# A change to a kernel

A Trainium2 kernel in Tile for eight cores. Each change is traced through the code before it is run; then its result is given, and at the end why.

## The inputs

From the reference program:

~~~python
kernel_name = 'mk_macaron_d2_jaxref_r8_62f761'
~~~

The reference program's inputs, by name, type and shape, before any split over the cores:

~~~text
L0_attn_x: bfloat16 [4, 512, 128]
L0_attn_qkv_w: bfloat16 [3072, 128]
L0_attn_out_w: bfloat16 [128, 1024]
L0_attn_bias_p: bfloat16 [16, 1, 1]
L0_attn_bias_a: bfloat16 [16, 1, 1]
L0_attn_rope_freqs: bfloat16 [32]
L0_ffn_gate_w: bfloat16 [32, 128]
L0_ffn_gate_b: bfloat16 [32]
L0_ffn_w1: bfloat16 [32, 129, 512]
L0_ffn_w2: bfloat16 [32, 513, 128]
L1_attn_Wq: bfloat16 [128, 128]
L1_attn_Wk: bfloat16 [128, 128]
L1_attn_Wv: bfloat16 [128, 128]
L1_attn_Wo: bfloat16 [128, 128]
L1_ffn_w_gate: bfloat16 [352, 128]
L1_ffn_w_up: bfloat16 [352, 128]
L1_ffn_w_down: bfloat16 [128, 352]
~~~

## The kernel

This version passes the check below. Parts that the changes do not touch are left out, as marked.

~~~python
import numpy as np
import concourse.bass as bass
from concourse.replica_groups import get_hbm_peer
from concourse import mybir
BF = mybir.dt.bfloat16
F32 = mybir.dt.float32
FR = mybir.dt.float32r
F16 = mybir.dt.float16
I32 = mybir.dt.int32
A = mybir.AluOpType
AF = mybir.ActivationFunctionType
AX = mybir.AxisListType
G = [list(range(8))]
EPS = 1e-5
MAGIC = 1.5 * 2.0**22
RTIE = 1.0 + 2.0**-21
def input_shard_spec():
    e8 = ("core_a", "core_b", "hbm")
    return {
        "L0_attn_x": (("core_a", "core_b"), None, None),
        "L0_attn_out_w": (None, "hbm"),
        "L0_attn_bias_p": ("hbm", None, None),
# ... lines 23 to 63 left out
def kernel(tc, ins, outs):
    nc = tc.nc
    out = outs[0]
    V, S, T, P = nc.vector, nc.scalar, nc.tensor, nc.gpsimd
# ... lines 68 to 75 left out
    with contextlib.ExitStack() as es:
        cp = es.enter_context(tc.sbuf_pool(name="const", bufs=1))
        wp = es.enter_context(tc.sbuf_pool(name="work", bufs=1))
# ... lines 79 to 81 left out
        def ct(shape, dt, name):
            return cp.tile(shape, dt, name=name)
        mmc = [0]
        def mm_tile(name="mm", dt=F32, slot=None):
            if slot is None:
                slot = mmc[0] % 2
                mmc[0] += 1
            return ps_mm.tile([128, 512 if dt == F32 else 1024], dt, name=name, tag="mm%d" % slot)
        def acc_pair(name):
            return [ps_acc.tile([128, 512], F32, name=name + str(i), tag="acc%d" % i) for i in range(2)]
        def act_tables(set_id, ap):
            S.add_instruction(
                mybir.InstLoadActFuncSet(
                    act_func_set_id=set_id, name=nc.get_next_instruction_name(),
                    ins=[S.lower_ap(ap)], outs=[S.lower_ap(ap)],
                )
            )
        ET = mybir.EngineType
        es.enter_context(tc.manual_schedule(engines={ET.PE, ET.Activation, ET.DVE, ET.Pool}))
        fillers = []
        def F(n=1):
            for _ in range(n):
                if fillers:
                    fillers.pop(0)()
        pos = ct([128, 512], F32, "pos")
        P.iota(pos[:], [[1, 512]], base=0, channel_multiplier=0, allow_small_or_imprecise_dtypes=True)
        dist = wp.tile([128, 896], F32, name="dist", tag="ee", bufs=3)
# ... lines 109 to 121 left out
        for i in range(4):
            nc.sync.dma_start(out=frb[32 * i : 32 * i + 32, :], in_=ins["L0_attn_rope_freqs"][:].unsqueeze(1))
        w1 = ins["L0_ffn_w1"]
        w2 = ins["L0_ffn_w2"]
# ... lines 126 to 186 left out
        Lt = wp.tile([128, 8, 896], F32, name="Lt", tag="lt")
        Et = wp.tile([128, 8, 512], F32, name="Et", tag="every")
        VH = ct([128, 4, 8, 128], FR, "VH")
# ... lines 190 to 192 left out
        ang = wp.tile([128, 512], F32, name="ang", tag="ta", bufs=2)
        nn = wp.tile([128, 512], F32, name="nn", tag="tb", bufs=2)
        RB = 1.5 * 2.0**23
        C1 = 6.28125
        C2 = float(2 * np.pi - C1)
        PI = 3.1415925
        ropes = [
            lambda: V.tensor_copy(frq[:], frb[:]),
            lambda: V.tensor_scalar(ang[:], pos[:], frq[:, 0:1], None, A.mult),
            lambda: V.tensor_scalar(nn[:], ang[:], float(1 / (2 * np.pi)), RB, A.mult, A.add),
            lambda: V.tensor_scalar(nn[:], nn[:], RB, None, A.subtract),
            lambda: V.scalar_tensor_tensor(ang[:], nn[:], -C1, ang[:], A.mult, A.add),
            lambda: V.scalar_tensor_tensor(ang[:], nn[:], -C2, ang[:], A.mult, A.add),
            lambda: V.tensor_scalar(nn[:], ang[:], float(np.pi / 2), float(-2 * np.pi), A.is_gt, A.mult),
            lambda: V.scalar_tensor_tensor(nn[:], ang[:], float(np.pi / 2), nn[:], A.add, A.add),
            lambda: V.tensor_scalar(ang[:], ang[:], PI, -PI, A.min, A.max),
            lambda: V.tensor_scalar(nn[:], nn[:], PI, -PI, A.min, A.max),
        ]
        def R(n):
            for _ in range(n):
                if ropes:
                    ropes.pop(0)()
        def sines():
            act_tables(9, hg6[:])
            S.activation(cosT[:], nn[:], AF.Sin)
            S.activation(sinT[:], ang[:], AF.Sin)
            P.tensor_scalar(sinT[:], sinT[:], cst[:, 256:257], None, A.mult)
        def bias_tables(h0, h1):
            for h in range(h0, h1):
                S.activation(Lt[:, h, :], dist[:], AF.Ln, scale=pac[:, 1, h : h + 1], bias=1.0)
        def bias_factors(h0, h1):
            for h in range(h0, h1):
                S.activation(Et[:, h, :], Lt[:, h, 256:768], AF.Exp, scale=pac[:, 2, h : h + 1])
        def w_transposes(j):
            ps = ps_sc.tile([128, 2048], BF, name="wtp", tag="sc")
            for t in range(4):
                T.transpose(ps[:, t * 128 : t * 128 + 128], wqkv[:, j, t, :] if j < 3 else owb[:, t, :], identb[:])
            if j == 3:
                V.tensor_copy(owT[:].rearrange("p t d -> p (t d)"), ps[:, 0:512])
                return
            V.tensor_copy(wT[:, j, :], ps[:, 0:512])
            if j < 2:
                src = wT[:, j, :].rearrange("p (h two f) -> p h two f", two=2, f=32)
                dst = wR[:, j, :].rearrange("p (h two f) -> p h two f", two=2, f=32)
                P.tensor_copy(dst[:, :, 0, :], src[:, :, 1, :])
                P.tensor_copy(dst[:, :, 1, :], src[:, :, 0, :])
        gs = ct([128, 2], F32, "gs")
        g2 = ct([128, 2], F32, "g2")
        uns = ct([128, 1], F32, "uns")
        unsi = ct([128, 1], I32, "unsi")
        safe8 = ct([128, 1], F32, "safe8")
        def gram(j):
            gp = ps_sc.tile([128, 2, 512], F32, name="gram", tag="sc")[:, 0, :]
            for t in range(4):
                w_ = wT[:, j, t * 128 : t * 128 + 128]
                T.matmul(gp[:, t * 128 : t * 128 + 128], w_, w_, start=True, stop=True)
            gj = wp.tile([128, 512], F32, name="gj", tag="pt", bufs=4)
            S.activation(gj[:], gp, AF.Square, accum_out=gs[:, j : j + 1])
        def gram_flag():
            gp = ps_sc.tile([128, 2, 512], F32, name="gram", tag="sc")[:, 0, :]
            T.matmul(gp[:, 0:2], onesf[:], gs[:], start=True, stop=True)
            V.tensor_copy(g2[:], gp[:, 0:2])
            V.tensor_scalar(uns[:], g2[:, 0:1], g2[:, 1:2], float(30.0**4 / 2.0**16), A.mult, A.is_ge)
            V.tensor_copy(unsi[:], uns[:])
            V.tensor_scalar(safe8[:], uns[:], -0.125, 0.125, A.mult, A.add)
        def bias_params():
            V.tensor_scalar(pac[:, 0:2, :], pa[:], 0.01, None, A.max)
            V.tensor_scalar(pac[:, 2, :], pac[:, 0, :], -1.0, None, A.mult)
            V.tensor_scalar(pac[:, 0, :], pac[:, 0, :], -8.0, None, A.mult)
        x32 = ct([128, 4, 128], F32, "x32")
        V.tensor_copy(x32[:], xb[:])
        def layernorm(x, nt, xn, during=None):
            st = wp.tile([128, nt, 6], F32, name="lnst", tag="lnst")
            mv = wp.tile([128, nt, 2], F32, name="lnmv", tag="lnmv")
            for t in range(nt):
                V.bn_stats(st[:, t, :], x[:, t, :])
            for t in range(nt):
                V.bn_aggr(mv[:, t, :], st[:, t, :])
            rs = wp.tile([128, nt], F32, name="lnrs", tag="lnrs")
            S.activation(rs[:], mv[:, :, 1], AF.Ln, bias=epsc[:, 0:1])
            S.activation(rs[:], rs[:], AF.Exp, scale=-0.5)
            if during:
                during()
            for t in range(nt):
                V.tensor_scalar(xn[:, t, :], x[:, t, :], mv[:, t, 0:1], rs[:, t : t + 1], A.subtract, A.mult)
        def transpose_split(xn, nt, xh, xl):
            ps = mm_tile("xT")
            for t in range(nt):
                T.transpose(ps[:, t * 128 : t * 128 + 128], xn[:, t, :], ident)
            S.copy(xh, ps[:, 0 : nt * 128])
            V.tensor_tensor(xl, ps[:, 0 : nt * 128], xh, A.subtract)
        def transpose_hi(xn, nt, xh):
            ps = mm_tile("xT", slot=1)
            for t in range(nt):
                T.transpose(ps[:, t * 128 : t * 128 + 128], xn[:, t, :], ident)
            S.copy(xh, ps[:, 0 : nt * 128])
            return ps
        def warm_up(n, wu=None):
            if wu is None:
                wu = acc_pair("warm")[0][:]
            for i in range(n):
                T.matmul(wu, wT[:, 0, 0:128], wT[:, i % 3, :], start=True, stop=True)
        def quant(x, nb, np_, dst, floor, tag, xn=None, c=None, gate=None):
            am = wp.tile([np_, nb], F32, name="qam", tag=tag + "am")
            V.tensor_reduce(am[:], x, AX.X, A.max, apply_absolute_value=True)
            yield
            sc = wp.tile([np_, nb], F32, name="qsc", tag=tag + "sc")
            V.tensor_scalar(sc[:], am[:], 1.0 / 6.0, floor, A.mult, A.max)
            yield
            rs = wp.tile([np_, nb], F32, name="qrs", tag=tag + "rs")
            V.tensor_scalar(rs[:], sc[:], RTIE, None, A.mult)
            yield
            V.reciprocal(rs[:], rs[:])
            if gate:
                gate(rs)
            yield
            V.tensor_tensor(xn, x, rs[:].unsqueeze(2).to_broadcast([np_, nb, 16]), A.mult)
            yield
            V.tensor_scalar(c.bitcast(I32), xn.bitcast(I32), 0x7F800000, None, A.bitwise_and)
            yield
            V.tensor_scalar(c, c, 1.0, MAGIC, A.max, A.mult)
            yield
            V.tensor_tensor(xn, xn, c, A.add)
            yield
            V.tensor_tensor(xn, xn, c, A.subtract)
            yield
            V.tensor_tensor(dst, xn, sc[:].unsqueeze(2).to_broadcast([np_, nb, 16]), A.mult)
            yield
        bg = [iter(())]
        def B(n):
            for _ in range(n):
                next(bg[0], None)
        gwT = ct([128, 64], BF, "gwT")
        def prep_gate():
            ps = mm_tile("gwps", BF)
            T.transpose(ps[:, 0:32], gwb[:], identb[0:32, 0:32])
            V.tensor_copy(gwT[:].rearrange("p (l e) -> p l e", l=2), ps[:, 0:32].unsqueeze(1).to_broadcast([128, 2, 32]))
        def moe(xn, xh, xl, idx):
            lg = mm_tile("lg")
            T.matmul(lg[0:64, :], gwT[:], xh, start=True, stop=False)
            T.matmul(lg[0:64, :], gwT[:], xl, start=False, stop=True)
            F()
            v8 = wp.tile([64, 8], F32, name="v8", tag="v8")
            V.max(v8[:], lg[0:64, :])
            nm = wp.tile([64, 1], F32, name="nm", tag="nm")
            V.tensor_scalar(nm[:], v8[:, 0:1], -1.0, None, A.mult)
            ex = wp.tile([64, 512], F32, name="ex", tag="av0", bufs=2)[:]
            sm = wp.tile([64, 1], F32, name="sm", tag="sm")
            S.activation(ex, lg[0:64, :], AF.Exp, bias=nm[:, 0:1], accum_out=sm[:])
            mk = wp.tile([64, 512], F32, name="mk", tag="mk")
            V.tensor_scalar(mk[:], lg[0:64, :], v8[:, 7:8], None, A.is_ge)
            F()
            rs = wp.tile([64, 1], F32, name="mrs", tag="mrs")
            V.reciprocal(rs[:], sm[:])
            M = wp.tile([64, 512], F32, name="M", tag="M")
            V.scalar_tensor_tensor(M[:], ex, rs[:, 0:1], mk[:], A.mult, A.mult)
            R(1)
            mt = mm_tile("mt")
            for t in range(4):
                T.transpose(mt[:, t * 32 : t * 32 + 32], M[0:32, t * 128 : t * 128 + 128], ident[0:32, 0:32])
            MT = wp.tile([128, 4, 32], F32, name="MT", tag="MT")
            V.tensor_copy(MT[:].rearrange("p t e -> p (t e)"), mt[:, 0:128])
            F()
            mg = mm_tile("mg")
            for t in range(4):
                T.matmul(mg[:, 0:32], xn[:, t, :], MT[:, t, :], start=(t == 0), stop=(t == 3))
            ms = wp.tile([128, 8, 4], F32, name="ms", tag="ms")
            V.tensor_copy(ms[:].rearrange("p a b -> p (a b)"), mg[:, 0:32])
            mr = wp.tile([128, 8, 4], F32, name="mr", tag="mr")
            with tc.collective(replica_groups=G, shared_outs=[mr[:]], sems=1, alternate_barrier_sems=True) as cc:
                inc = cc.remote_dma_broadcast_einops(mr[:], ms[:], remote_sem=cc.sems[0], rearrange="R P S F -> S P R F")
                F(2)
                hp = mm_tile("hp")
                for ec in range(16):
                    T.matmul(
                        hp[:, ec * 16 : ec * 16 + 16], b1sb[:, ec // 4, (ec % 4) * 128 : (ec % 4) * 128 + 128], onesz[:],
                        start=(ec == 0), stop=False, skip_group_check=True,
                    )
                cc.wait_inc(cc.sems[0], inc, acquire=[mr[:]])
            mhl = wp.tile([128, 4, 2, 8], F16, name="mhl", tag="mhl")
            mre = mr[:].rearrange("p r e -> p e r")
            V.tensor_copy(mhl[:, :, 0, :], mre)
            V.tensor_tensor(mhl[:, :, 1, :], mre, mhl[:, :, 0, :], A.subtract)
            for ec in range(16):
                e, c = ec // 4, ec % 4
                T.matmul(
                    hp[:, ec * 16 : ec * 16 + 16], w1sb[:, e, c * 128 : c * 128 + 128],
                    mhl[:, e].rearrange("p a b -> p (a b)"), start=False, stop=(ec == 15), skip_group_check=True,
                )
            B(4)
            hs = wp.tile([128, 16, 8], F32, name="hs", tag="hs")
            V.tensor_reduce(hs[:], hp[:, 0:256].rearrange("p (a l r) -> p a r l", l=2, r=8), AX.X, A.add)
            hg = wp.tile([128, 16, 8], F32, name="hg", tag="hg")
            S.activation(hg[:], hs[:], AF.Gelu)
            F()
            act_tables(6, hg6[0:1, 0:1])
            B(2)
            hh = wp.tile([128, 16, 2, 8], F16, name="hh", tag="hh")
            V.tensor_copy(hh[:, :, 0, :], hg[:])
            V.tensor_tensor(hh[:, :, 1, :], hg[:], hh[:, :, 0, :], A.subtract)
            F()
            osb = wp.tile([16, 512], F32, name="osb", tag="mk")
            for e in range(4):
                if e % 2 == 0:
                    op = mm_tile("op", slot=e // 2)
                    T.matmul(
                        op[0:16, 0:256], onesz[:], b2sb[:, e : e + 2].rearrange("o e d -> o (e d)"),
                        start=True, stop=False, skip_group_check=True,
                    )
                for c in range(4):
                    T.matmul(
                        op[0:16, e % 2 * 128 : e % 2 * 128 + 128], hh[:, e * 4 + c].rearrange("p l r -> p (l r)"), w2sb[:, e, c, :],
                        start=False, stop=(e % 2 == 1 and c == 3), skip_group_check=True,
                    )
                if e % 2:
                    V.tensor_copy(osb[:, 256 * (e // 2) : 256 * (e // 2) + 256], op[0:16, 0:256])
            oall = wp.tile([64, 128], F32, name="oall", tag="oall")
            with tc.collective(replica_groups=G, shared_outs=[oall[:]], sems=1, alternate_barrier_sems=True) as cc:
                inc = 0
                for l in range(2):
                    inc += cc.remote_dma_broadcast_einops(
                        oall[32 * l : 32 * l + 32, :], osb[8 * l : 8 * l + 8, :], remote_sem=cc.sems[0],
                        rearrange="R S (e d) -> S (R e) d", sizes={"e": 4},
                    )
                B(3)
                F(2)
                cc.wait_inc(cc.sems[0], inc, acquire=[oall[:]])
            return M, oall
        wall = ct([128, 8, 152], F32, "wall")
        wsrc = ct([128, 152], F32, "wsrc")
        def blocks(ap):
            return ap.rearrange("p (b s) -> p b s", s=16)
        def prep_weights():
            wa = wp.tile([128, 2, 512], F32, name="wa", tag="pt", bufs=4)
# ... lines 427 to 429 left out
            V.memset(wsrc[:], 0.0)
            yield
            yield from quant(blocks(wf), 16, 96, blocks(wz), 1e-12, "w", blocks(wn), blocks(wc))
            ps = ps_sc.tile([128, 2, 512], F32, name="wgp", tag="sc")[:, 0, :]
            T.transpose(ps[:, 0:44], wz[0:44, 0:128], ident[0:44, 0:44])
            T.transpose(ps[:, 44:88], wz[0:44, 128:256], ident[0:44, 0:44])
            T.transpose(ps[0:88, 88:120], wz[64:96, 0:88], ident[64:96, 64:96])
            T.transpose(ps[0:88, 120:152], wz[64:96, 88:176], ident[64:96, 64:96])
            yield
            S.copy(wsrc[:, 0:88], ps[:, 0:88])
            S.copy(
                wsrc[0:88, 88:152].rearrange("p (s h o) -> p s h o", s=2, h=2),
                ps[0:88, 88:152].rearrange("p (s o h) -> p s h o", s=2, h=2),
            )
            yield
        bg[0] = prep_weights()
        xn = ct([128, 4, 128], F32, "xn")
        xh = ct([128, 512], F16, "xh")
        xl = ct([128, 512], F16, "xl")
        layernorm(x32, 4, xn)
        bias_params()
        R(1)
        prep_gate()
        transpose_split(xn, 4, xh[:], xl[:])
        bias_tables(0, 2)
        wqp = ct([128, 2, 2, 128], BF, "wqp")
# ... lines 456 to 472 left out
        def value_ones():
            for t in range(4):
                P.tensor_copy(VH[:, t, :, 64:128], onesf[:, 0:64].unsqueeze(1).to_broadcast([128, 8, 64]))
        fillers += [
            lambda: (R(1)),
# ... lines 478 to 485 left out
        ]
        M, oall = moe(xn, xh[:], xl[:], 0)
        attn1_weights()
        yp = mm_tile("yp")
        for t in range(4):
            T.matmul(yp[:, t * 128 : t * 128 + 128], M[:, t * 128 : t * 128 + 128], oall[:], start=True, stop=True)
        xf = x32[:].rearrange("p t d -> p (t d)")
        V.scalar_tensor_tensor(xf, yp[:], 0.5, xf, A.mult, A.add)
        layernorm(x32, 4, xn, lambda: B(2))
        warm_up(8)
        xps = transpose_hi(xn, 4, xh[:])
        bias_factors(2, 4)
        VL = wp.tile([128, 4, 8, 64], FR, name="VL", tag="vl8")
        def project_v(t, vp):
            T.matmul(vp, xh[:, t * 128 : t * 128 + 128], wT[:, 2, :], start=True, stop=False)
            T.matmul(vp, xl[:, t * 128 : t * 128 + 128], wT[:, 2, :], start=False, stop=True)
        def values_high(t, vp):
            S.copy(VH[:, t, :, 0:64], vp.rearrange("p (h f) -> p h f", f=64))
        def values_rest(t, vp):
            T.matmul(vp, negid[:], VH[:, t, :, 0:64], start=False, stop=True, skip_group_check=True)
        def values_low(t, vp):
            S.copy(VL[:, t], vp.rearrange("p (h f) -> p h f", f=64))
        oT = wp.tile([128, 4, 512], F32, name="oT", tag="big8")
        halves = {}
        def project_mm(pr, j, a, slot=0):
            p_ = mm_tile("qa", slot=slot)
            T.matmul(p_[:], (wT, wR)[a][:, j, pr * 128 : pr * 128 + 128], xh[:], start=True, stop=True)
            return p_
        def project_rot(p_, j, a):
            t_ = wp.tile([128, 512], F32, name="ta", tag=("ta", "tb")[a], bufs=2)
            V.tensor_tensor(t_[:], p_[:], (cosT, sinT)[a][:], A.mult)
            if a == 0:
                halves[0] = t_
                return None
            qr = wp.tile([128, 512], FR, name="qr%d" % j, tag="qr%d" % j, bufs=2)
            P.tensor_tensor(qr[:], halves[0][:], t_[:], A.add)
            return qr
        def project(pr, j):
            project_rot(project_mm(pr, j, 0), j, 0)
            return project_rot(project_mm(pr, j, 1), j, 1)
        def attn0(true_max):
# ... lines 527 to 530 left out
            def row_max(pr):
                q_, k_ = rots[pr]
                if True:
                    mrow = wp.tile([1, 2, 512], F32, name="mrow", tag="rc")
                    mcol = wp.tile([128, 2, 4], F32, name="mcol", tag="mcol")
                    for i in range(2):
                        for t in range(4):
                            sc = ps_sc.tile([128, 2, 512], F32, name="scm", tag="sc")
                            T.matmul(
                                sc[:, 0, :], q_[64 * i : 64 * i + 64, t * 128 : t * 128 + 128], k_[64 * i : 64 * i + 64, :],
                                start=True, stop=True, tile_position=(64 * i, 0),
                            )
                            zz = wp.tile([128, 2, 512], F32, name="zm", tag="ee", bufs=3)
                            V.scalar_tensor_tensor(
                                zz[:, 0, :], Lt[:, 2 * pr + i, 384 - 128 * t : 896 - 128 * t], pac[:, 0, 2 * pr + i : 2 * pr + i + 1],
                                sc[:, 0, :], A.mult, A.add,
                            )
                            V.tensor_reduce(mcol[:, i, t : t + 1], zz[:, 0, :], AX.X, A.max, negate=True)
                            mp = mm_tile("mp", slot=0)
                            T.transpose(mp[0:1, 0:128], mcol[:, i, t : t + 1], ident)
                            V.tensor_copy(mrow[:, i, t * 128 : t * 128 + 128], mp[0:1, 0:128])
                mrows[pr] = mrow
            def scores(pr, kt):
# ... lines 554 to 556 left out
                sc = ps_sc.tile([128, 2, 512], F32, name="sc", tag="sc")
                for i in range(2):
                    T.matmul(
                        sc[:, i, :], k_[64 * i : 64 * i + 64, kt * 128 : kt * 128 + 128], q_[64 * i : 64 * i + 64, :],
                        start=True, stop=not true_max, tile_position=(64 * i, 0), skip_group_check=true_max,
                    )
                    if true_max:
                        T.matmul(sc[:, i, :], onesf[0:1, :], mrows[pr][:, i, :], start=False, stop=True, skip_group_check=True)
                scs[pr, kt] = sc
            def probs(pr, kt, between=None):
                sc = scs[pr, kt]
                zz = wp.tile([128, 2, 512], F32, name="zz", tag="ee", bufs=3)
                pt = wp.tile([128, 2, 512], FR, name="pt", tag="pt", bufs=4)
                if kt == 1 and not true_max:
                    S.activation(zz[:], sc[:], AF.Exp, scale=safe8[:, 0:1])
                    P.tensor_tensor(pt[:], zz[:], Et[:, 2 * pr : 2 * pr + 2, :], A.mult)
                else:
                    for i in range(2):
                        h = 2 * pr + i
                        V.scalar_tensor_tensor(
                            zz[:, i, :], Lt[:, h, 384 - 128 * kt : 896 - 128 * kt], pac[:, 0, h : h + 1], sc[:, i, :], A.mult, A.add
                        )
                    if between:
                        between()
                    S.activation(pt[:], zz[:], AF.Exp, scale=0.125 if true_max else safe8[:, 0:1])
                return pt
            def values(pr, kt, pt, acc, first, last):
                for i in range(2):
                    h = 2 * pr + i
                    T.matmul(acc[i][:], VH[:, kt, h, :], pt[:, i, :], start=first, stop=False, skip_group_check=True)
                    T.matmul(acc[i][0:64, :], VL[:, kt, h, :], pt[:, i, :], start=False, stop=last, skip_group_check=True)
            rcs = {}
            def normalize(pr, acc):
                rc = [wp.tile([64, 2, 256], F32, name="rc", tag=("ta", "tb")[c], bufs=2) for c in range(2)]
                for c in range(2):
                    for i in range(2):
                        S.activation(rc[c][:, i, :], acc[i][64:128, 256 * c : 256 * c + 256], AF.Ln)
                for c in range(2):
                    S.activation(rc[c][:], rc[c][:], AF.Exp, scale=-1.0)
                    for i in range(2):
                        V.tensor_tensor(
                            oT[64 * i : 64 * i + 64, pr, 256 * c : 256 * c + 256],
                            acc[i][0:64, 256 * c : 256 * c + 256], rc[c][:, i, :], A.mult,
                        )
            def evacuate(pr, acc):
                av = [wp.tile([128, 512], F32, name="av", tag="av%d" % i, bufs=2) for i in range(2)]
                S.copy(av[0][:], acc[0][:])
                V.tensor_copy(av[1][:], acc[1][:])
                rcs[pr] = av
            def normalize_ln(pr):
                rc = wp.tile([64, 2, 512], F32, name="rc", tag="rc")
                for i in range(2):
                    S.activation(rc[:, i, :], rcs[pr][i][64:128], AF.Ln)
                rcs[pr] = (rcs[pr], rc)
            def normalize_sb(pr):
                av, rc = rcs[pr]
                S.activation(rc[:], rc[:], AF.Exp, scale=-1.0)
            def normalize_mul(pr):
                av, rc = rcs[pr]
                for i in range(2):
                    (V if i < pr else P).tensor_tensor(
                        oT[64 * i : 64 * i + 64, pr, :], av[i][0:64, :], rc[:, i, :], A.mult
                    )
            def out_proj(pr):
                if not yps:
                    yps.append(mm_tile("yo", slot=1))
                yp = yps[0]
                for t in range(4):
                    T.matmul(
                        yp[:, t * 128 : t * 128 + 128], oT[:, pr, t * 128 : t * 128 + 128], owT[:, pr, :],
                        start=(pr == 0 and t == 0), stop=(pr == 3), skip_group_check=True,
                    )
            if true_max:
                rots[0] = [project(0, j) for j in range(2)]
            else:
                V.tensor_tensor(xl[:], xps[:, 0:512], xh[:], A.subtract)
                rots[0] = []
                first = []
                for j in range(2):
                    p_ = ps_sc.tile([128, 2, 512], F32, name="qa0", tag="sc")
# ... lines 637 to 643 left out
                for j in range(2):
                    t_ = [wp.tile([128, 512], F32, name="ta", tag=("ta", "tb")[a], bufs=2) for a in range(2)]
                    for a in range(2):
                        V.tensor_tensor(t_[a][:], first[j][:, a, :], (cosT, sinT)[a][:], A.mult)
                    qr = wp.tile([128, 512], FR, name="qr%d" % j, tag="qr%d" % j, bufs=2)
                    (P if j == 0 else V).tensor_tensor(qr[:], t_[0][:], t_[1][:], A.add)
                    rots[0].append(qr)
                B(99)
# ... lines 652 to 656 left out
            if true_max:
                units = [(pr, kt) for pr in range(4) for kt in range(4)]
                for pr in range(4):
# ... lines 660 to 665 left out
                    if pr < 3:
                        rots[pr + 1] = [project(pr + 1, j) for j in range(2)]
            else:
                units = [(pr, kt) for pr in range(4) for kt in (1, 0, 2, 3)]
                parts = [(pr, j, a) for pr in range(1, 4) for j in range(2) for a in range(2)]
                pmm = {}
                def part_mm(k):
                    if k < 12:
                        pmm[k] = project_mm(*parts[k], slot=k % 2 if k < 7 else 0)
                def part_rot(k):
                    if k < 12:
                        pr_, j_, a_ = parts[k]
                        q_ = project_rot(pmm[k], j_, a_)
                        if a_ == 1:
                            rots.setdefault(pr_, []).append(q_)
# ... lines 681 to 687 left out
                def do_values(w):
                    pw = w // 4
                    if w % 4 == 0:
                        return
                    if w % 4 == 1:
                        accs[pw] = acc_pair("acc")
                    values(pw, units[w][1], pts[w], accs[pw], w % 4 == 1, w % 4 == 3)
                def first_values(pw):
                    values(pw, 1, pts[4 * pw], accs[pw], False, False)
# ... lines 697 to 699 left out
                    def next_first():
                        if u < 15:
                            pts[u + 1] = probs(*units[u + 1])
# ... lines 703 to 764 left out
        ysb = wp.tile([128, 512], F32, name="ysb", tag="ysb")
        flag = nc.values_load(unsi[0:1, 0:1], min_val=0, max_val=1)
        attn0(False)
        with tc.If(flag > 0):
            attn0(True)
        def pair_exchange(dst, src, during=None):
            with tc.collective(replica_groups=G, shared_outs=[dst], sems=1, alternate_barrier_sems=True) as cc:
                for arm in tc.SwitchCoreId([ET.Pool], n=128):
                    peer = get_hbm_peer(arm.pa)
                    cc.remote_dma(
                        dst, src, remote_sem=cc.sems[0], pid=peer.peer_pid, routing_id=peer.peer_routing_id,
                        dma_engine_mask=peer.peer_dma_mask,
                    )
                if during:
                    during()
                cc.wait_inc(cc.sems[0], 16, acquire=[dst])
        ypart = wp.tile([128, 512], F32, name="ypart", tag="every")
        pair_exchange(ypart[:], ysb[:], lambda: V.tensor_tensor(xf, xf, ysb[:], A.add))
        V.tensor_tensor(xf, xf, ypart[:], A.add)
        l1b = wp.tile([128, 7168], FR, name="l1b", tag="lt")
        V1 = l1b[:, 0:4096].rearrange("p (t h f) -> p t h f", t=4, f=128)
        grp = l1b[:, 4096:4608].rearrange("p (i f) -> p i f", f=128)
        pick = ct([128, 2, 192], F32, "pick")
        def attn1_pads():
            P.memset(pick[:], 0.0)
            for t in range(2):
                P.tensor_copy(pick[:, t, 64:128], ident[:, t:128:2])
            zr = wp.tile([128, 512], F32, name="zr", tag="ee", bufs=3)
            P.memset(zr[:], 0.0)
            for i in range(8):
                P.tensor_copy(l1b[:, 512 * i : 512 * i + 512], zr[:])
            b_ = V1[:, 0, 0, 64:80]
            for t in range(4):
                d_ = bass.AP(
                    tensor=b_.tensor, offset=b_.offset + 1024 * t, ap=[list(b_.ap[0]), [512, 2], [144, 4], [1, 16]]
                )
                P.tensor_copy(d_, onesf[:].rearrange("p (g i f) -> p g i f", g=2, f=16))
        layernorm(x32, 4, xn)
        transpose_split(xn, 4, xh[:], xl[:])
        M, oall = moe(xn, xh[:], xl[:], 1)
        xo = ct([128, 2, 128], F32, "xo")
        V.tensor_copy(xo[:], x32[:, bass.ds(half * 2, 2), :])
        Mo = ct([64, 256], F32, "Mo")
        V.tensor_copy(Mo[:], M[:, bass.ds(half * 256, 256)])
        yp = mm_tile("yp2")
        for t in range(2):
            T.matmul(yp[:, t * 128 : t * 128 + 128], Mo[:, t * 128 : t * 128 + 128], oall[:], start=True, stop=True)
        xof = xo[:].rearrange("p t d -> p (t d)")
        V.scalar_tensor_tensor(xof, yp[:, 0:256], 0.5, xof, A.mult, A.add)
        attn1_pads()
        xno = ct([128, 2, 128], F32, "xno")
        def together(gens, lead=0):
            for _ in range(lead):
                next(gens[0], None)
            live = list(gens)
            while live:
                for g_ in list(live):
                    if next(g_, 0) is not None:
                        live.remove(g_)
        def ffn(dst, nw, ng):
            mv, rs, gus, ths = [], [], [None] * 2, [None] * 2
            for t in range(2):
                st = wp.tile([128, 6], F32, name="lnst", tag="lnst%d" % t)
                mv.append(wp.tile([128, 2], F32, name="lnmv", tag="lnmv%d" % t))
                rs.append(wp.tile([128, 1], F32, name="lnrs", tag="lnrs%d" % t))
                V.bn_stats(st[:], xo[:, t, :])
                V.bn_aggr(mv[t][:], st[:])
                S.activation(rs[t][:], mv[t][:, 1:2], AF.Ln, bias=epsc[:, 0:1])
                S.activation(rs[t][:], rs[t][:], AF.Exp, scale=-0.5)
            act_tables(18, hg6[:])
            warm_up(nw)
            def gate_up(t):
                V.tensor_scalar(xno[:, t, :], xo[:, t, :], mv[t][:, 0:1], rs[t][:], A.subtract, A.mult)
                yield
                xw = wp.tile([128, 3, 128], F32, name="xw", tag="xw%d" % t)
                yield from quant(
                    blocks(xno[:, t, :]), 8, 128, blocks(xw[:, 2, :]), 1e-12, "x%d" % t, blocks(xw[:, 0, :]), blocks(xw[:, 1, :])
                )
                xp = mm_tile("xqT", slot=t)
                T.transpose(xp[:, 0:128], xw[:, 2, :], ident)
                xqT = wp.tile([128, 128], F32, name="xqTs", tag="xqTs%d" % t)
                S.copy(xqT[:], xp[:, 0:128])
                yield
                if t == 0:
                    yield
                gu = ps_sc.tile([128, 2, 512], F32, name="gu", tag="sc")
                for j in range(2):
                    T.matmul(gu[:, j, 0:352], xqT[:], wall[:, :, 44 * j : 44 * j + 44], start=True, stop=True)
                yield
                th = wp.tile([128, 512], F32, name="th", tag="ta", bufs=2)
                S.activation(th[:, 0:352], gu[:, 0, 0:352], AF.Silu)
                gus[t], ths[t] = gu, th
            together([gate_up(0), gate_up(1)], 1)
            act_tables(6, hg6[:])
            yps = acc_pair("ffy")
            parts = [(h_, s_, 176 * h_ + 88 * s_, 88 + 32 * s_ + 16 * h_) for h_ in range(2) for s_ in range(2)]
            def add(t):
                V.scalar_tensor_tensor(dst[t], yps[t][:, 0:128], 0.5, xo[:, t, :], A.mult, A.add)
            def gate(t, n):
                def busy(scale):
                    wu = ps_sc.tile([128, 2, 512], F32, name="warm", tag="sc")
                    T.matmul(wu[0:22, 0, 0:128], scale[:], onesf[:], start=True, stop=True)
                    warm_up(n, wu[:, 0, :])
                return busy
            def hidden(t, n):
                gu = gus[t]
                a_ = wp.tile([128, 2, 512], F32, name="ffa", tag="pt", bufs=4)
                b_ = wp.tile([128, 2, 512], F32, name="ffb", tag="pt", bufs=4)
                h, hn, hc, hq = a_[:, 0, 0:352], a_[:, 1, 0:352], b_[:, 0, 0:352], b_[:, 1, 0:352]
                V.tensor_tensor(h, ths[t][:, 0:352], gu[:, 1, 0:352], A.mult)
                yield
                yield from quant(blocks(h), 22, 128, blocks(hq), 1e-12, "h%d" % t, blocks(hn), blocks(hc), gate(t, n) if n else None)
                hp = mm_tile("hqT", slot=t)
                for c, (h_, s_, i0, o0) in enumerate(parts):
                    T.transpose(hp[0:88, c * 128 : c * 128 + 128], hq[:, i0 : i0 + 88], ident)
                hqT = wp.tile([128, 512], F32, name="hqTs", tag="tb", bufs=2)
                S.copy(hqT[0:88, :], hp[0:88, :])
                hqTs[t] = hqT
            def down(t):
                for c, (h_, s_, i0, o0) in enumerate(parts):
                    T.matmul(
                        yps[t][:, 0:128], hqTs[t][0:88, c * 128 : c * 128 + 128], wall[0:88, :, o0 : o0 + 16],
                        start=(c == 0), stop=(c == 3),
                    )
            hqTs = {}
            together([hidden(0, ng), hidden(1, 0)], 2)
            down(0)
            down(1)
            add(0)
            add(1)
        ffn([xo[:, t, :] for t in range(2)], 14, 13)
        def warm_scores(n):
            warm_up(n, ps_sc.tile([128, 2, 512], F32, name="warm", tag="sc")[:, 0, :])
        warm_scores(8)
        layernorm(xo, 2, xno)
        xhl = ct([128, 2, 256], F16, "xhl")
        transpose_split(xno, 2, xhl[:, 0, :], xhl[:, 1, :])
        warm_scores(9)
        xpart = wp.tile([128, 2, 256], F16, name="xpart", tag="every")
        def own_tokens():
            V.tensor_copy(xh[:, bass.ds(half * 256, 256)], xhl[:, 0, :])
            P.tensor_copy(xl[:, bass.ds(half * 256, 256)], xhl[:, 1, :])
        pair_exchange(xpart[:].rearrange("p l f -> p (l f)"), xhl[:].rearrange("p l f -> p (l f)"), own_tokens)
        V.tensor_copy(xh[:, bass.ds((1 - half) * 256, 256)], xpart[:, 0, :])
        S.copy(xl[:, bass.ds((1 - half) * 256, 256)], xpart[:, 1, :])
        yT = wp.tile([128, 2, 512], F32, name="yT", tag="vl8")
        qk1 = wp.tile([128, 2, 2, 512], FR, name="qk1", tag="big8")
        nmx = ct([128, 2, 2], F32, "nmx")
        un1 = ct([128, 2], F32, "un1")
        un2 = ct([128, 2], F32, "un2")
        safe1 = ct([128, 2], F32, "safe1")
        un1i = ct([128, 1], I32, "un1i")
        IR8 = float(1 / np.sqrt(8.0))
        pqs = []
        for g in range(2):
            pq = ps_sc.tile([128, 2, 512], F32, name="pq", tag="sc")
            for j in range(2):
                T.matmul(pq[:, j, :], wqp[:, j, g, :], xh[:], start=True, stop=False)
                T.matmul(pq[:, j, :], wqp[:, j, g, :], xl[:], start=False, stop=False)
                T.matmul(pq[:, j, :], augw[:, j, g, :], augp[:], start=False, stop=True)
            pqs.append(pq)
        def v1_slots(g, l):
            b_ = V1[:, 0, 4 * g, 8 * l : 8 * l + 8]
            return bass.AP(tensor=b_.tensor, offset=b_.offset, ap=[list(b_.ap[0]), [1024, 4], [144, 4], [1, 8]])
        def split(g):
            hq_ = wp.tile([128, 2, 512], FR, name="hq_", tag="pt", bufs=4)
            S.copy(hq_[:], pqs[g][:])
            sq = wp.tile([128, 2, 512], FR, name="sq", tag="pt", bufs=4)
            S.activation(sq[:], hq_[:].bitcast(F32), AF.Square)
            for j in range(2):
                V.scalar_tensor_tensor(
                    qk1[:, g, j, :], hq_[:, j, :].bitcast(F32), cst[:, 257 + j : 258 + j], pqs[g][:, j, :], A.mult, A.add
                )
            return sq
        def norm_max(g, sq, nr, j0, j1):
            for j in range(j0, j1):
                T.matmul(nr[j - j0][:], grp8[:], sq[:, j, :], start=True, stop=True)
            for j in range(j0, j1):
                V.tensor_reduce(nmx[:, g, j : j + 1], nr[j - j0][:], AX.X, A.max)
        def unsafe_a(g):
            V.tensor_tensor(un1[:, g : g + 1], nmx[:, g, 0:1], nmx[:, g, 1:2], A.mult)
            V.tensor_scalar(un1[:, g : g + 1], un1[:, g : g + 1], 8.0 * 60.0**2, None, A.is_ge)
        def unsafe_b(g):
            fp_ = mm_tile("fp", slot=0)
            T.matmul(fp_[:, 0:1], onesf[:], un1[:, g : g + 1], start=True, stop=True)
            V.tensor_scalar(safe1[:, g : g + 1], fp_[:, 0:1], 0.5, IR8, A.is_lt, A.mult)
            V.tensor_copy(un2[:, g : g + 1], fp_[:, 0:1])
        sq0 = split(0)
        nr0 = acc_pair("nr")
        norm_max(0, sq0, nr0, 0, 2)
        unsafe_a(0)
        units1 = [(g, kt, hs) for g in range(2) for kt in range(4) for hs in ((0, 1), (2, 3))]
        def scores1(g, kt, hs):
            q0 = kt * 128
            n = 512 - q0
            sc = ps_sc.tile([128, 2, 512], F32, name="sc1", tag="sc")
            pl = sc[:, :, 0:n]
            for a, i in enumerate(hs):
                T.matmul(
                    pl[:, a, :], qk1[32 * i : 32 * i + 32, g, 1, q0 : q0 + 128],
                    qk1[32 * i : 32 * i + 32, g, 0, q0:512], start=True, stop=False,
                    tile_position=(32 * i, 0), skip_group_check=True,
                )
            for a in range(len(hs)):
                T.matmul(pl[:, a, 0:128], identb[:], maskb[:], start=False, stop=True, skip_group_check=True)
            return pl
        first1 = scores1(*units1[0])
        vp = mm_tile("v1p", slot=1)
        for t in range(4):
            T.matmul(vp[:, t * 64 : t * 64 + 64], xh[:, t * 128 : t * 128 + 128], wv1[:], start=True, stop=False)
            T.matmul(vp[:, t * 64 : t * 64 + 64], xl[:, t * 128 : t * 128 + 128], wv1[:], start=False, stop=True)
        vsrc = [vp[:, 0:256].rearrange("p (t g i f) -> p t g i f", t=4, g=2, f=8)[:, :, g] for g in range(2)]
        def values_in(l):
            for g in range(2):
                if l == 0:
                    S.copy(v1_slots(g, 0), vsrc[g])
                else:
                    V.tensor_tensor(v1_slots(g, 1), vsrc[g], v1_slots(g, 0).bitcast(F32), A.subtract)
        warm_up(3, mm_tile("warm", slot=0))
        unsafe_b(0)
# ... lines 985 to 987 left out
        def pair_tokens(xq, t, k):
            T.matmul(
                xq[:, t * 128 : t * 128 + 128], pick[:, t, 64 - 64 * k : 192 - 64 * k], xo[:, k, :],
                start=(k == 0), stop=(k == 1),
            )
        def attn1(fast):
            zp = []
            def values(aa, g, kt, hs, p1):
                q0 = kt * 128
                for a, i in enumerate(hs):
                    T.matmul(
                        aa[g][:, q0:512], V1[:, kt, g * 4 + i, :], p1[:, a, :],
                        start=(kt == 0 and i == 0), stop=(kt == 3 and i == 3), skip_group_check=True,
                    )
            def normalize(g, aa, cols):
                rcs = []
                for k, (c0, c1) in enumerate(cols):
                    rc = wp.tile([64, 512], F32, name="rc1", tag=("ta", "tb")[k], bufs=2)[:, c0:c1]
                    S.activation(rc, aa[g][64:128, c0:c1], AF.Ln)
                    rcs.append(rc)
                for (c0, c1), rc in zip(cols, rcs):
                    S.activation(rc, rc, AF.Exp, scale=-1.0)
                    V.tensor_tensor(yT[0:64, g, c0:c1], aa[g][0:64, c0:c1], rc, A.mult)
            def out_proj(g, t0, t1):
                if not zp:
                    zp.append(mm_tile("z1", slot=1))
                for t in range(t0, t1):
                    q0 = t // 2 * 256 + t % 2
                    T.matmul(
                        zp[0][:, t * 128 : t * 128 + 128], yT[0:64, g, q0 : q0 + 255 : 2], wo1[0:64, g, :],
                        start=(g == 0 and t == 0), stop=(g == 1), skip_group_check=True,
                    )
            sq_ = [first1 if fast else scores1(*units1[0])]
            if fast:
                warm_up(5)
# ... lines 1023 to 1026 left out
            for u, (g, kt, hs) in enumerate(units1):
                n = 512 - kt * 128
                pl = sq_.pop(0)
                pt = wp.tile([128, 2, 512], FR, name="p1", tag=("ee", "pt")[u % 2], bufs=3 + u % 2)
                p1 = pt[:, :, 0:n]
                S.activation(p1, pl, AF.Exp, scale=safe1[:, g : g + 1] if fast else IR8)
                if u + 2 < 16:
                    sq_.append(scores1(*units1[u + 2]))
                if prev is not None:
                    values(*prev)
                if fast and u == 6:
# ... lines 1038 to 1048 left out
                if fast and u == 5:
                    unsafe_b(1)
                    V.tensor_tensor(un2[:, 0:1], un2[:, 0:1], un2[:, 1:2], A.add)
                    V.tensor_copy(un1i[:], un2[:, 0:1])
                if fast and u == 7:
# ... lines 1054 to 1067 left out
        def subtract_max():
            mpad = wp.tile([128, 4, 128], F32, name="mpad", tag="ta", bufs=2)
            for g in range(2):
                V.memset(mpad[:], 0.0)
                for i in range(4):
                    for t in range(4):
                        n = t * 128 + 128
                        sc = ps_sc.tile([128, 2, 512], F32, name="scm", tag="sc")
                        T.matmul(
                            sc[:, 0, 0:n], qk1[32 * i : 32 * i + 32, g, 0, t * 128 : n], qk1[32 * i : 32 * i + 32, g, 1, 0:n],
                            start=True, stop=False, tile_position=(32 * i, 0), skip_group_check=True,
                        )
                        T.matmul(sc[:, 0, t * 128 : n], maskb[:], identb[:], start=False, stop=True, skip_group_check=True)
                        V.tensor_reduce(mpad[:, t, 32 * i + 27 : 32 * i + 28], sc[:, 0, 0:n], AX.X, A.max, negate=True)
                        V.tensor_copy(mpad[:, t, 32 * i + 28 : 32 * i + 29], mpad[:, t, 32 * i + 27 : 32 * i + 28])
                mp = mm_tile("mp", slot=0)
                for t in range(4):
                    T.transpose(mp[:, t * 128 : t * 128 + 128], mpad[:, t, :], ident)
                mh = wp.tile([128, 512], FR, name="mh", tag="tb", bufs=2)
                S.copy(mh[:], mp[:])
                ml = wp.tile([128, 512], FR, name="ml", tag="tb", bufs=2)
                V.scalar_tensor_tensor(ml[:], mh[:].bitcast(F32), cst[:, 259:260], mp[:], A.mult, A.add)
                V.tensor_tensor(qk1[:, g, 0, :], qk1[:, g, 0, :].bitcast(F32), ml[:].bitcast(F32), A.add)
        zo = wp.tile([128, 2, 128], F32, name="zo", tag="ex")
        zw = wp.tile([128, 2, 128], F32, name="zw", tag="mk")
# ... lines 1093 to 1097 left out
        zpart = wp.tile([128, 256], F32, name="zpart", tag="every")
        pair_exchange(
            zpart[:], zo[:].rearrange("p t d -> p (t d)"), lambda: V.tensor_tensor(xo[:], xo[:], zw[:], A.add)
        )
        V.tensor_tensor(xof, xof, zpart[:], A.add)
        obs = [ct([128, 128], BF, "ob%d" % t) for t in range(2)]
        every = wp.tile([128, 8, 256], BF, name="every", tag="lt")
# ... lines 1105 to 1118 left out
~~~

## The check

Each version is built for the chip and then run in the instruction-level simulator with its race detector on. The run must end, and the outputs must be finite and agree with the reference within bounds. A version can fail by a data race, a semaphore race, a deadlock, NaN or inf, wrong values, a read of memory that it has not written, or a refusal by the build. The simulator fills memory that was never written with NaN and refuses most reads of bytes that still belong to an earlier tile. Tile gives a tile its slot at its first write; tiles of one tag take their slots in the order in which the code first writes them, while other ready work may be reordered; a deadlock over slots is found when the kernel is built.

## Change 1, to the kernel above

~~~diff
--- before.py
+++ after.py
@@ -292,7 +292,7 @@
                 wu = acc_pair("warm")[0][:]
             for i in range(n):
                 T.matmul(wu, wT[:, 0, 0:128], wT[:, i % 3, :], start=True, stop=True)
-        def quant(x, nb, np_, dst, floor, tag, xn=None, c=None, gate=None):
+        def quant(x, nb, np_, dst, floor, tag, xn=None, c=None, gate=None, side=None):
             am = wp.tile([np_, nb], F32, name="qam", tag=tag + "am")
             V.tensor_reduce(am[:], x, AX.X, A.max, apply_absolute_value=True)
             yield
@@ -306,7 +306,19 @@
             if gate:
                 gate(rs)
             yield
-            V.tensor_tensor(xn, x, rs[:].unsqueeze(2).to_broadcast([np_, nb, 16]), A.mult)
+            n0 = nb
+            if side is not None:
+                n0 = nb - side.shape[2]
+                sx, sh = side[:, 0], [np_, nb - n0, 16]
+                P.tensor_tensor(sx, x[:, n0:nb], rs[:, n0:nb].unsqueeze(2).to_broadcast(sh), A.mult)
+                P.tensor_scalar(side[:, 1].bitcast(I32), sx.bitcast(I32), 0x7F800000, None, A.bitwise_and)
+                P.tensor_scalar(side[:, 1], side[:, 1], 1.0, MAGIC, A.max, A.mult)
+                P.tensor_tensor(sx, sx, side[:, 1], A.add)
+                P.tensor_tensor(sx, sx, side[:, 1], A.subtract)
+                P.tensor_tensor(dst[:, n0:nb], sx, sc[:, n0:nb].unsqueeze(2).to_broadcast(sh), A.mult)
+                xn, c = xn[:, 0:n0], c[:, 0:n0]
+            sh0 = [np_, n0, 16]
+            V.tensor_tensor(xn, x[:, 0:n0], rs[:, 0:n0].unsqueeze(2).to_broadcast(sh0), A.mult)
             yield
             V.tensor_scalar(c.bitcast(I32), xn.bitcast(I32), 0x7F800000, None, A.bitwise_and)
             yield
@@ -316,7 +328,7 @@
             yield
             V.tensor_tensor(xn, xn, c, A.subtract)
             yield
-            V.tensor_tensor(dst, xn, sc[:].unsqueeze(2).to_broadcast([np_, nb, 16]), A.mult)
+            V.tensor_tensor(dst[:, 0:n0], xn, sc[:, 0:n0].unsqueeze(2).to_broadcast(sh0), A.mult)
             yield
         bg = [iter(())]
         def B(n):
@@ -873,7 +885,10 @@
                 h, hn, hc, hq = a_[:, 0, 0:352], a_[:, 1, 0:352], b_[:, 0, 0:352], b_[:, 1, 0:352]
                 V.tensor_tensor(h, ths[t][:, 0:352], gu[:, 1, 0:352], A.mult)
                 yield
-                yield from quant(blocks(h), 22, 128, blocks(hq), 1e-12, "h%d" % t, blocks(hn), blocks(hc), gate(t, n) if n else None)
+                side = wp.tile([128, 2, 6, 16], F32, name="ffs", tag="ffs%d" % t)
+                yield from quant(
+                    blocks(h), 22, 128, blocks(hq), 1e-12, "h%d" % t, blocks(hn), blocks(hc), gate(t, n) if n else None, side[:]
+                )
                 hp = mm_tile("hqT", slot=t)
                 for c, (h_, s_, i0, o0) in enumerate(parts):
                     T.transpose(hp[0:88, c * 128 : c * 128 + 128], hq[:, i0 : i0 + 88], ident)
~~~

### Trace

1. The hunks, in order.
 - Hunk 1 adds `side=None` to `quant`; no memory is touched.
 - Hunk 2 replaces the first multiply of `quant`. With `side` given, `n0 = nb - side.shape[2]`, and six `P.` instructions compute blocks n0 to nb into `dst`, using `side` as scratch. `xn` and `c` are narrowed, and the Vector multiply is narrowed to blocks 0 to n0.
 - Hunk 3 narrows the last Vector multiply to `dst[:, 0:n0]`.
 - Hunk 4, in `hidden`, adds the work-pool tile `side` of `[128, 2, 6, 16]` F32, tags `ffs0` and `ffs1`, and passes `side[:]`.
 - No semaphore, PSUM bank or DMA is named by any hunk.

2. Callers without `side`. `prep_weights` calls `quant(blocks(wf), 16, 96, blocks(wz), ...)`, so n0 = 16, `sh0 = [96, 16, 16]`, and `x[:, 0:16]` and `rs[:, 0:16]` are the whole operands. `gate_up` gives nb = 8 and `sh0 = [128, 8, 16]`, again whole. `n0 = nb` precedes the `if`, so `sh0` is always defined. These two callers execute the same arithmetic as before.

3. Shapes in `hidden`. `blocks(h)` over 352 columns gives `[128, 22, 16]`. `side[:]` has `shape[2]` = 6, so n0 = 16. `sx = side[:, 0]` is `[128, 6, 16]` and `sh = [128, 6, 16]`. `x[:, 16:22]`, `rs[:, 16:22]`, `sc[:, 16:22]` and `dst[:, 16:22]` all have six blocks. The Vector side has `sh0 = [128, 16, 16]` with `xn[:, 0:16]` and `c[:, 0:16]`. Blocks 0..15 and 16..21 cover all 22 once, so every column of `hq` that a transpose reads is written. The four `parts` start at 0, 88, 176 and 264, the last ending at 352, the end of block 21.

4. Does the Pool chain read anything before it is written? `sx` is first written by the first `P.tensor_tensor`, from `x`, produced by `V.tensor_tensor(h, ...)`, and from `rs`, produced by `V.reciprocal(rs[:], rs[:])` one yield earlier. `side[:, 1]` is written by the bitwise instruction before the max and multiply read it. `sc` was written three yields earlier. Each read has an earlier writer under the same tile name, and all of them are emitted first in the generator's own order.

5. Does `together([hidden(0, ng), hidden(1, 0)], 2)` mix the two generators' scratch? For t = 0 the tags are `ffs0`, `h0am`, `h0sc`, `h0rs`; for t = 1 they are `ffs1`, `h1am`, `h1sc`, `h1rs`. `a_` and `b_` use tag `pt` with four buffers: two for each t, four live. No scratch of one generator is the other's. The interleave therefore only alters which instruction comes next in a queue.

6. Are the new cross-engine accesses ordered? Vector writes `h`, `rs` and `sc`, and Pool reads them; Pool writes `dst[:, 16:22]`, and `T.transpose(hp[0:88, ...], hq[:, i0 : i0 + 88], ident)` reads it. Part 2 starts at column 176 and ends at 264, crossing column 256, so it reads bytes of both engines. Tile records each access of a tile and makes the semaphores for such dependencies, and `manual_schedule` here only lists engines; nothing printed drops those waits. Vector concurrently writes `hq` columns 0..255, and Pool 256..351, disjoint bytes. `hn` and `hc` receive only Vector writes up to column 255. No unordered overlap appears.

7. Pool to Pool through SBUF. The Trainium skill's GPSIMD Engine Reference warns that consecutive Pool instructions do not bar one core from another when partitions cross cores. Here every operand starts at partition 0 with 128 partitions, so core k reads in instruction N+1 only what core k wrote in instruction N. The recorded RAW on `side` covers the rest of the chain.

8. Can the new queue entries deadlock? Pool's six instructions wait on Vector's `h`, `rs` and `sc`, all emitted earlier. Vector's later instructions of this call do not wait on Pool. The transposes wait for both. `gate(rs)` emits one matmul reading `rs` and then warm-up matmuls reading `wT`, all writing an `sc`-tag PSUM tile; it waits for neither `side` nor Pool. All edges run forward in emission order, so no cycle forms. A later reuse of a `pt` slot waits also for Pool, which always finishes.

9. Legality of each Pool operand. All six have only SBUF operands: `a_`, `b_`, `rs`, `sc` and `side` come from `wp`, so the ban on PSUM for GpSimd is not touched. The `gu` PSUM read stays on Vector. Partition counts are 128 and all offsets are multiples of 4 bytes. The passing code already issues fp32 `P.tensor_tensor` with add and mult and `P.tensor_scalar` with mult. New on Pool are `A.subtract`, `A.max`, and `A.bitwise_and` on an I32 view of 0x7F800000.

10. Is the integer mask legal and exact on Pool? The Trainium skill's DVE page on scalar operands and raw-bit mode describes the raw path for the Vector engine; whether GpSimd takes a 32-bit bitwise `tensor_scalar` the Trainium skill does not say. The GPSIMD page says that ordinary elementwise work computes in fp32, with an exception only for 32-bit integer add. If the mask were refused the failure would be H; if it went through fp32 the exponent would be garbled. Neither is shown by a printed line, so it remains the open risk.

11. Arithmetic otherwise. The Pool chain repeats x·rs, the exponent mask, max with 1.0, times MAGIC, add, subtract, times sc. Rounding by the add and subtract of MAGIC·c relies on fp32 storage between instructions, and `sx` is F32, so the grid is the same as in Vector's blocks.

12. Space. `side` is 2·6·16·4 = 768 bytes per partition, and two tags make 1,536 bytes. The pool total cannot be formed with the allocations left out. The addition is small.

13. Weighing. Coverage of the blocks, first writes, tags, ordering and queues all close. The riskiest new access is `P.tensor_scalar(side[:, 1].bitcast(I32), sx.bitcast(I32), 0x7F800000, None, A.bitwise_and)`: its bytes are settled by the preceding `P.tensor_tensor(sx, ...)`, while its legality on Pool stays unproved. The forecast is a narrow pass, with a refusal by the build over that instruction as the main alternative.

Verdict before the run: it passes the check (chance of passing: 52 in 100).

### Result

The version was refused by the build.

~~~text
AssertionError: tensor_scalar on nc.gpsimd: op0=bitwise_and and op1=bypass must each be one of bypass, add, subtract, mult, max, min, is_equal, is_gt, is_ge, is_le, is_lt, the Pool engine's TENSOR_SCALAR op set (neuron-cc: NCC_IXCG966 "Instruction engine check failed (Pool)"; a bit-vector op pair is a Vector-engine-only form there, NCC_IBIR766). not_equal and the bit-vector ops run on nc.vector.tensor_scalar; divide, pow, mod and abs_max on neither engine's tensor_scalar
~~~

## Why change 1 failed

Another version passed the same check. Against the failing version:

~~~diff
--- before.py
+++ after.py
@@ -306,21 +306,21 @@
             if gate:
                 gate(rs)
             yield
+            V.tensor_tensor(xn, x, rs[:].unsqueeze(2).to_broadcast([np_, nb, 16]), A.mult)
+            yield
             n0 = nb
-            if side is not None:
+            if side is None:
+                V.tensor_scalar(c.bitcast(I32), xn.bitcast(I32), 0x7F800000, None, A.bitwise_and)
+            else:
                 n0 = nb - side.shape[2]
-                sx, sh = side[:, 0], [np_, nb - n0, 16]
-                P.tensor_tensor(sx, x[:, n0:nb], rs[:, n0:nb].unsqueeze(2).to_broadcast(sh), A.mult)
-                P.tensor_scalar(side[:, 1].bitcast(I32), sx.bitcast(I32), 0x7F800000, None, A.bitwise_and)
-                P.tensor_scalar(side[:, 1], side[:, 1], 1.0, MAGIC, A.max, A.mult)
-                P.tensor_tensor(sx, sx, side[:, 1], A.add)
-                P.tensor_tensor(sx, sx, side[:, 1], A.subtract)
-                P.tensor_tensor(dst[:, n0:nb], sx, sc[:, n0:nb].unsqueeze(2).to_broadcast(sh), A.mult)
+                sx, sc_ = side[:, 0], side[:, 1]
+                V.tensor_scalar(sc_.bitcast(I32), xn[:, n0:nb].bitcast(I32), 0x7F800000, None, A.bitwise_and)
+                P.tensor_scalar(sc_, sc_, 1.0, MAGIC, A.max, A.mult)
+                P.tensor_tensor(sx, xn[:, n0:nb], sc_, A.add)
+                P.tensor_tensor(sx, sx, sc_, A.subtract)
+                P.tensor_tensor(dst[:, n0:nb], sx, sc[:, n0:nb].unsqueeze(2).to_broadcast([np_, nb - n0, 16]), A.mult)
                 xn, c = xn[:, 0:n0], c[:, 0:n0]
-            sh0 = [np_, n0, 16]
-            V.tensor_tensor(xn, x[:, 0:n0], rs[:, 0:n0].unsqueeze(2).to_broadcast(sh0), A.mult)
-            yield
-            V.tensor_scalar(c.bitcast(I32), xn.bitcast(I32), 0x7F800000, None, A.bitwise_and)
+                V.tensor_scalar(c.bitcast(I32), xn.bitcast(I32), 0x7F800000, None, A.bitwise_and)
             yield
             V.tensor_scalar(c, c, 1.0, MAGIC, A.max, A.mult)
             yield
@@ -328,7 +328,7 @@
             yield
             V.tensor_tensor(xn, xn, c, A.subtract)
             yield
-            V.tensor_tensor(dst[:, 0:n0], xn, sc[:, 0:n0].unsqueeze(2).to_broadcast(sh0), A.mult)
+            V.tensor_tensor(dst[:, 0:n0], xn, sc[:, 0:n0].unsqueeze(2).to_broadcast([np_, n0, 16]), A.mult)
             yield
         bg = [iter(())]
         def B(n):
~~~

The build stops at `P.tensor_scalar(side[:, 1].bitcast(I32), sx.bitcast(I32), 0x7F800000, None, A.bitwise_and)`. Here `P` is `nc.gpsimd`, and the message gives the rule: a `tensor_scalar` on that engine may use only bypass, add, subtract, mult, max, min and the five comparisons is_equal, is_gt, is_ge, is_le and is_lt, while bit-vector ops run on `nc.vector.tensor_scalar`. With a first operation of `bitwise_and` and no second one (`op1=bypass`), the first operation alone is outside the set. The branch is reached when `hidden` passes `side[:]` to `quant`; the other two callers leave `side` at `None` and never emit the line.

The rule comes from the message. The skill pages describe raw-bit mode for the Vector engine and give no operation list for a Pool `tensor_scalar`.

The repair cures the cause. It does the Vector multiply over all 22 blocks, masks blocks 16 to 21 with `V.tensor_scalar(sc_.bitcast(I32), xn[:, n0:nb].bitcast(I32), 0x7F800000, None, A.bitwise_and)`, and leaves Pool only max with mult, add, subtract and mult, all in the allowed set for `tensor_scalar` or accepted as `tensor_tensor` in the passing version. In the kernel before the change, the mask stood on `V`, which is what protected it.

On a chip. The build refuses this version, so no program exists and nothing reaches a chip.

The trace in hindsight. Step 10 asked the right question about the right line, then left it as an open risk, and step 13 called it a narrow pass. That forecast let the silence of the pages count in favour of Pool taking the mask. The printed code was a hint only: the one mask printed, `V.tensor_scalar(c.bitcast(I32), xn.bitcast(I32), 0x7F800000, None, A.bitwise_and)`, is on `V`, its visible Pool `tensor_scalar` uses `A.mult`, and the DVE page places the bit path in the Vector engine. That should have made the refusal the leading forecast.

Step 9 also grouped `A.subtract` and `A.max` with the mask as equally new; the message lists both for a Pool `tensor_scalar`, and the passing version runs `A.max` there and `A.subtract` as a Pool `tensor_tensor`, so only the mask was at fault. Step 8's claim that later Vector instructions of the call do not wait on Pool is unaffected: the build stopped before any schedule, and the passing version keeps that split. The counts in steps 3 and 12 (16 plus 6 blocks, 768 bytes per tile) hold.

To carry over. When a change moves a `tensor_scalar` from the Vector engine to GpSimd, check each ALU operation against Pool's own set; a bitwise operation such as `A.bitwise_and` must stay on Vector.
